# A change to a kernel

A Trainium2 kernel in raw Bass. Each change is traced through the code before it is run; then its result is given, and at the end why.

## The inputs

From the reference program:

~~~python
kernel_name = 'mk_perceiver_d1_seqx_r4_0f7a23'
~~~

The reference program's inputs, by name, type and shape:

~~~text
x: float32 [8, 64, 256]
ctx_1024: float32 [8, 1601, 256]
mask_BxSxS2_bf0: bool [8, 64, 1601]
L0_xattn_Wq: float32 [256, 256]
L0_xattn_bq: float32 [256]
L0_xattn_Wk: float32 [256, 256]
L0_xattn_bk: float32 [256]
L0_xattn_Wv: float32 [256, 256]
L0_xattn_bv: float32 [256]
L0_xattn_Wo: float32 [256, 256]
L0_xattn_bo: float32 [256]
L0_attn_Wq: float32 [16, 16, 256]
L0_attn_bq: float32 [16, 16]
L0_attn_Wk: float32 [16, 16, 256]
L0_attn_bk: float32 [16, 16]
L0_attn_Wv: float32 [16, 16, 256]
L0_attn_bv: float32 [16, 16]
L0_attn_Wo: float32 [256, 256]
L0_attn_bo: float32 [256]
L0_ffn_W_r: float32 [256, 256]
L0_ffn_W_k: float32 [256, 256]
L0_ffn_W_v: float32 [256, 256]
L0_ffn_mu_r: float32 [256]
L0_ffn_mu_k: float32 [256]
~~~

## The kernel

This version passes the check below. Parts that the changes do not touch are left out, as marked.

~~~python
import concourse.bass as bass
from concourse import mybir
from contextlib import ExitStack
F32 = mybir.dt.float32
F32R = mybir.dt.float32r
BF16 = mybir.dt.bfloat16
I32 = mybir.dt.int32
U8 = mybir.dt.uint8
ALU = mybir.AluOpType
ACT = mybir.ActivationFunctionType
AX = mybir.AxisListType
P = 128
C_ID, C_PAIR, C_HEAD, C_SIDE = 0, 128, 160, 168
CONSTS = 176
class Ring:
    def __init__(self, banks, filled, freed, per_batch=0):
        self.banks, self.filled, self.freed = banks, filled, freed
        self.n, self.turns = len(banks), per_batch // len(banks)
    def bank(self, u):
        return self.banks[u % self.n]
    def count(self, u, batch):
        return batch * self.turns + u // self.n if self.turns else u // self.n
    def wait_free(self, eng, u, batch=0):
        if u >= self.n:
            eng.wait_ge(self.freed[u % self.n], self.count(u, batch))
    def wait_filled(self, eng, u, batch=0):
        eng.wait_ge(self.filled[u % self.n], self.count(u, batch) + 1)
    def last_fills(self, us):
        last = {}
        for u in us:
            last[u % self.n] = u
        return [(n, u // self.n + 1) for n, u in last.items()]
    def wait_taken(self, eng, us, batch=0):
        for n, count in self.last_fills(us):
            eng.wait_ge(self.freed[n], batch * self.turns + count if self.turns else count)
def perceiver_layer(
    nc, x, ctx, mask, Wq, bq, Wk, bk, Wv, bv, Wo, bo,
    sWq, sbq, sWk, sbk, sWv, sbv, sWo, sbo, fWr, fWk, fWv, mu_r, mu_k, consts, out,
):
    B, LQ, D = x.shape
    LK = ctx.shape[1]
    H = 16
    DK = D // H
    DH = D // P
    G = H // 2
    PAIR = 2 * DK
    KT = -(-LK // P)
    KTAIL = LK - (KT - 1) * P
    KPAD = KT * P
    CH = 402
    NCH = 4
    KS = NCH * CH
    T = B * LQ
    TJ = T // P
    LAST = B - 1
    QSCALE = -1.0 / DK ** 0.5
    MASKED = 2.0 ** 60
    PADDED = 2.0 ** 100
    EPS = 1e-5
    RSQRT_SEED = 0x5F3759DF
    assert T % P == 0 and KS >= LK and CH % 2 == 0 and 2 * LQ == P
    PT_TILES = [range(0, 4), range(4, 7), range(7, 10), range(10, 13)]
    NV = NC = (KT + 1) // 2
    NK = DH * NCH
    SIDE = [
        [("V", 0), ("V", 1), ("V", 2)],
        [("V", 3), ("V", 4), ("V", 5)],
        [("V", 6), ("C", 0), ("C", 1), ("C", 2), ("C", 3)],
        [("C", 4), ("C", 5), ("C", 6)],
        [("K", 0), ("K", 1), ("K", 2)],
        [("K", 3), ("K", 4), ("K", 5)],
        [("K", 6), ("K", 7)],
        [],
    ]
    NW = 7
    SIDE_LAST = [
        SIDE[0],
        SIDE[1],
        [("V", 6), ("W", 0), ("W", 1), ("Y", 0)],
        [("W", 2), ("Y", 1)],
        [("W", 3), ("W", 4), ("X", 0), ("Y", 2)],
        [("W", 5), ("W", 6), ("X", 1)],
        [("X", 2), ("QK", 0)],
        [("QK", 1), ("QK", 2)],
    ]
    EARLY = TJ - 1
    def uses(side):
        order = []
        for g in range(G):
            order += [("PT", g, f) for f in range(len(PT_TILES))] + side[g]
        return {item: n for n, item in enumerate(order)}
    USE, USE_LAST = uses(SIDE), uses(SIDE_LAST)
    PER = len(USE)
    FIRST = [("X", 0), ("X", 1), ("Q", 0), ("Q", 1)] + [("C", n) for n in range(NC)] + [("K", n) for n in range(NK)]
    FUSE = {item: n for n, item in enumerate(FIRST)}
    BASE = len(FIRST)
    STAGES = ["Y", "X", "QK", "V", "S0", "S1", "T0", "T1", "O", "OT", "Y2", "X3", "F", "FV"]
    SKEW = [0, 1, 2, 2]
    TAIL = sorted(((n, j) for n in range(len(STAGES)) for j in range(TJ) if j >= EARLY or n >= 3),
                  key=lambda nj: (nj[0] + SKEW[nj[1]], nj[1]))
    TAIL = [(STAGES[n], j) for n, j in TAIL]
    TUSE = {item: n for n, item in enumerate(TAIL)}
    with ExitStack() as stack:
        def sb(name, shape, dt):
            return stack.enter_context(nc.sbuf_tensor(name, shape, dt))
        def sem(name):
            return stack.enter_context(nc.semaphore(name))
# ... lines 108 to 123 left out
        attnT = sb("attnT", [P, DH, T], F32)
        xres = sb("xres", [P, TJ, D], F32)
        cst = sb("cst", [P, CONSTS], F32)
        cols = sb("cols", [P, 2, DH], F32)
# ... lines 128 to 133 left out
        recipT = sb("recipT", [P, P], F32)
        prod = sb("prod", [P, 2, LQ], F32)
        stats = sb("stats", [P, TJ, 6], F32)
        mv = sb("mv", [P, TJ, 2], F32)
        rstd = sb("rstd", [P, TJ], F32)
        newton = sb("newton", [P, 5, TJ], F32)
        newton_bits = sb("newton_bits", [P, 1, TJ], I32)
        sbv_col = sb("sbv_col", [P, 3, DH], F32)
        sbo_row = sb("sbo_row", [P, D], F32)
# ... lines 143 to 145 left out
        head_mask = cst[:, C_HEAD:C_HEAD + H // DH]
# ... lines 147 to 152 left out
        def part(flat, at, *shape):
            size = 1
            for s in shape:
                size *= s
            v = flat[:, at:at + size]
            if len(shape) == 2:
                return v.rearrange("p (a b) -> p a b", b=shape[1])
            if len(shape) == 3:
                return v.rearrange("p (a b c) -> p a b c", b=shape[1], c=shape[2])
            return v.rearrange("p (a b c d) -> p a b c d", b=shape[1], c=shape[2], d=shape[3])
# ... lines 163 to 169 left out
        score_banks = stack.enter_context(nc.psum_tensor("score_banks", [P, NCH, 512], F32))
        ring_banks = [stack.enter_context(nc.psum_tensor(f"ring{n}", [P, 512], F32)) for n in range(3)]
        pv_bank = stack.enter_context(nc.psum_tensor("pv_bank", [P, 512], F32))
        q_dram = nc.dram_tensor("q_stacks", (B, 3 * PAIR, G, P), F32, kind="Internal").ap()
# ... lines 174 to 198 left out
        prod_ready = sem("prod_ready")
        pv_free = sem("pv_free")
        ring = Ring(ring_banks, [sem(f"filled{n}") for n in range(3)], [sem(f"freed{n}") for n in range(3)], PER)
        tail_banks = [score_banks[:, n, :] for n in range(NCH)] + [r[:, :] for r in ring_banks] + [pv_bank[:, :]]
        tring = Ring(tail_banks, [sem(f"tfilled{n}") for n in range(8)], [sem(f"tfreed{n}") for n in range(8)])
        assert PER % 3 == 0
        def use(item, last=False):
            return BASE + (USE_LAST if last else USE)[item]
        w_nat = part(flat_k, 0, NW, DH, D)
        wT6 = part(flat_c, 0, 6, DH, D)
        wT1 = sb("wT1", [P, DH, D], F32)
        def wT(n):
            return wT6[:, n] if n < 6 else wT1
        W_Q, W_K, W_V, W_O, W_FR, W_FK, W_FV = range(NW)
        HH = H // DH
        VW = DK + 1
        at_k = NW * DH * D
        xn2 = part(flat_k, at_k, TJ, D)
        xnT2 = part(flat_k, at_k + TJ * D, TJ, DH, P)
        q2T = part(flat_k, 0, TJ, DH, P)
        k2T = part(flat_k, TJ * D, TJ, DH, P)
        xrT = part(flat_k, 2 * TJ * D, TJ, DH, P)
        xkT = part(flat_p, TJ * 2 * D, TJ, DH, P)
        k2_diag = part(flat_pT, 0, 2 * DH * 2, HH, LQ)
        p2T = part(flat_pT, 2 * DH * 2 * HH * LQ, 2 * DH, 4, P)
        p2 = part(flat_p, 0, 2 * DH, HH, LQ)
        v2 = part(flat_v, 0, TJ * 2, G, 2 * VW)
        o2 = part(flat_v, TJ * 2 * G * 2 * VW, TJ, D)
        kaT, gate = xnT2, xn2
        xn2_ready = sem("xn2_ready")
        diag_ready = [sem("diag_ready0"), sem("diag_ready1")]
        ones_ready = sem("ones_ready")
        p2_ready = [sem("p2_ready0"), sem("p2_ready1")]
        xn3_ready = sem("xn3_ready")
        scaled_ready = sem("scaled_ready")
        relu_ready = sem("relu_ready")
        ka_ready = sem("ka_ready")
        sum_ready = sem("sum_ready")
        def wait_qk(eng, j):
            if j < EARLY:
                ring.wait_taken(eng, [use(("QK", j), True)], LAST)
            else:
                tring.wait_taken(eng, [TUSE["QK", j]])
        max2 = sb("max2", [P, TJ, DH, HH], F32)
        recip2 = sb("recip2", [P, TJ, H], F32)
        block = stack.enter_context(nc.Block())
        @block.sync
        def _(sp):
            sp.dma_start(xres[:, :, :], x.rearrange("(j b) q d -> (b q) j d", b=2)).then_inc(x_loaded, 16)
            sp.dma_start(cst[:, :], consts).then_inc(x_loaded, 16)
            def load_context(b):
                src = ctx[b] if type(b) is int else \
                    ctx.rearrange("b s d -> (b s d)")[bass.ds(b, LK * D)].rearrange("(s d) -> s d", d=D)
                sp.dma_start(context[:, 0:KT - 1, :],
                             src[0:(KT - 1) * P, :].rearrange("(t p) d -> p t d", p=P)).then_inc(context_loaded, 16)
                sp.dma_start(context[0:KTAIL, KT - 1, :], src[(KT - 1) * P:LK, :]).then_inc(context_loaded, 16)
            def load_mask(b):
                for h2 in range(2):
                    src = mask[b] if type(b) is int else \
                        mask.rearrange("b q s -> (b q s)")[bass.ds(b, LQ * LK)].rearrange("(q s) -> q s", s=LK)
                    sp.dma_start(mask_b[h2 * LQ:(h2 + 1) * LQ, :], src).then_inc(mask_loaded, 16)
            def load_q(b, second):
                lo = second * G // 2
                src = q_dram[b] if type(b) is int else \
                    q_dram.rearrange("b r g c -> (b r g c)")[bass.ds(b, 3 * PAIR * G * P)]\
                    .rearrange("(r g c) -> r g c", g=G, c=P)
                sp.dma_start(q_stack[:, lo:lo + G // 2, :].bitcast(F32), src[:, lo:lo + G // 2, :])\
                  .then_inc(q_second_loaded if second else q_first_loaded, 16)
            def stack_keys(half):
                for p in range(4):
                    g = 4 * half + p
                    for n, which in enumerate((0, 0, 1)):
                        sp.dma_start(k_stack[n * PAIR:(n + 1) * PAIR, g, :].bitcast(F32),
                                     keysT[p * PAIR:(p + 1) * PAIR, which, half, :])\
                          .then_inc(stacked[g], 16)
# ... lines 274 to 294 left out
            def body(b, more):
                def known(v):
                    return v if type(v) is int else sp.snap(v)
# ... lines 298 to 313 left out
                if more:
                    sp.wait_ge(ring.filled[use(("C", NC - 1)) % 3], transposed)
                    sp.nop(nofuse=True)
                    load_context(context_at)
# ... lines 318 to 333 left out
            for n, w in enumerate((sWq, sWk, sWv, sWo, fWr, fWk, fWv)):
                w = w.rearrange("h d e -> (h d) e") if len(w.shape) == 3 else w
                sp.dma_start(w_nat[:, n], w.rearrange("(t p) n -> p t n", p=P)).then_inc(tail_w_loaded, 16)
            out_t = out.rearrange("(j b) q d -> (b q) j d", b=2)
            for j in range(TJ):
                sp.wait_ge(sum_ready, j + 1)
                sp.dma_start(out_t[:, j, :], xres[:, j, :]).then_inc(out_stored, 16)
            sp.wait_ge(out_stored, 16 * TJ)
        @block.gpsimd
        def _(pool):
            for n, v in enumerate((bq, bk)):
                pool.dma_start(cols[:, n, :], v.rearrange("(t p) -> p t", p=P),
                               allow_slow_non_contiguous=True).then_inc(small_loaded, 16)
            for n in range(2):
                pool.dma_start(bv_row[:, n, :], bv.rearrange("(a n) -> a n", a=1).broadcast_to([P, D]))\
                    .then_inc(small_loaded, 16)
            pool.dma_start(bo_row[:, :], bo.rearrange("(a n) -> a n", a=1).broadcast_to([P, D])).then_inc(small_loaded, 16)
            pool.dma_start(wo[:, :, :], Wo.rearrange("(t p) n -> p t n", p=P)).then_inc(small_loaded, 16)
            for n, v in enumerate((sbq, sbk, sbv)):
                pool.dma_start(sbv_col[:, n, :], v.rearrange("h d -> (h d)").rearrange("(t p) -> p t", p=P),
                               allow_slow_non_contiguous=True)\
                    .then_inc(small_loaded, 16)
            pool.dma_start(sbo_row[:, :], sbo.rearrange("(a n) -> a n", a=1).broadcast_to([P, D]))\
                .then_inc(small_loaded, 16)
            for n, v in enumerate((mu_r, mu_k)):
                pool.dma_start(mus[:, n, 0, :], v.rearrange("(t p) -> p t", p=P),
                               allow_slow_non_contiguous=True).then_inc(small_loaded, 16)
            pool.memset(ctxT_hi[:, :, LK:KPAD].bitcast(F32), 0.0).then_inc(pads_ready, 1)
            pool.memset(ctxT_lo[:, :, LK:KPAD].bitcast(F32), 0.0).then_inc(pads_ready, 1)
            pool.memset(mask_add[:, LK:KS], PADDED).then_inc(pads_ready, 1)
            for j in range(TJ):
                if j == 0:
                    pool.wait_ge(pv_free, 2 * B + 1)
                wait_qk(pool, j)
                if j >= 2:
                    tring.wait_filled(pool, TUSE["S1", j - 2])
                for b2 in range(2):
                    nc.gpsimd.tensor_tensor(
                        k2_diag[:, (j % 2) * 4 + 2 + b2],
                        k2T[:, j, 1, b2 * LQ:(b2 + 1) * LQ].unsqueeze(1).broadcast_to([P, HH, LQ]),
                        head_mask.unsqueeze(2).broadcast_to([P, HH, LQ]), ALU.mult).then_inc(diag_ready[1], 1)
        SMALL = 16 * 12
        PADS = 3
        @block.scalar
        def _(act):
            def copy(dst, src):
                return nc.scalar.activation(dst, src, ACT.Copy)
            def context_hi(n, u, b):
                tiles = min(2, KT - 2 * n)
                width = P * tiles if n < NC - 1 else KTAIL
                ring.wait_filled(act, u, b)
                src = ring.bank(u)[:, :].rearrange("p (t k) -> p t k", t=DH)[:, :, 0:width]
                copy(ctxT_hi[:, :, 2 * n * P:2 * n * P + width], src).then_inc(hi_ready, 1)
            def keys_hi(n, u, b, first=False):
                half, c = divmod(n, NCH)
                ring.wait_filled(act, u, b)
                if c == 0 and not first:
                    for g in range(4 * half, 4 * half + 4):
                        act.wait_ge(stacked[g], (b + 1) * 48)
                nc.scalar.activation(keysT[:, 0, half, c * CH:(c + 1) * CH].bitcast(F32R), ring.bank(u)[:, 0:CH],
                                     ACT.Identity, bias=cols[:, 1, half:half + 1]).then_inc(hi_ready, 1)
            def exps(b, g):
                s = b * G + g
                act.wait_ge(masked_ready, s + 1)
                nc.scalar.activation(probs[:, g % 2, 0:KS], probs[:, g % 2, 0:KS], ACT.Exp,
                                     bias=xmin[:, g % 2:g % 2 + 1], scale=-1.0,
                                     accum_out=psums[:, g:g + 1]).then_inc(probs_ready, 1)
            def take_qk(j, bank, freed):
                for n, dst in enumerate((q2T, k2T)):
                    for half in range(DH):
                        at = (n * DH + half) * P
                        last = nc.scalar.activation(dst[:, j, half], bank[:, at:at + P], ACT.Identity,
                                                    bias=sbv_col[:, n, half:half + 1])
                last.then_inc(freed, 1)
# ... lines 408 to 416 left out
            def body(b, last):
                for g in range(G):
                    for f, tiles in enumerate(PT_TILES):
                        u = use(("PT", g, f), last)
                        ring.wait_filled(act, u, b)
                        bank = ring.bank(u)
                        done = copy(probsT[:, g % 4, tiles[0]:tiles[-1] + 1, :],
                                    bank[:, 0:len(tiles) * P].rearrange("p (t c) -> p t c", c=P))
                        if g % 4 == 3 and f == len(PT_TILES) - 1:
                            done = copy(recipT[:, :], bank[:, 3 * P:4 * P])
                        done.then_inc(ring.freed[u % 3], 1)
# ... lines 428 to 450 left out
            body(LAST, True)
            act.wait_ge(pv_free, 2 * B + 1)
            for stage, j in TAIL:
                u = TUSE[stage, j]
                if stage in ("Y", "O", "Y2", "FV"):
                    continue
                tring.wait_filled(act, u)
                bank, freed = tring.bank(u), tring.freed[u % tring.n]
                if stage == "X":
# ... lines 460 to 469 left out
                elif stage in ("S0", "S1"):
                    half = int(stage[1])
                    tring.wait_taken(act, [u])
                    rows = p2[:, (j % 2) * 2 + half]
                    nc.scalar.activation(rows, rows, ACT.Exp, scale=DK ** -0.5).then_inc(p2_ready[half], 1)
                elif stage in ("T0", "T1"):
                    if j >= 2:
                        tring.wait_filled(act, TUSE["O", j - 2])
                    copy(p2T[:, (j % 2) * 2 + int(stage[1])], bank[:, :].rearrange("p (g c) -> p g c", c=P))                        .then_inc(freed, 1)
                elif stage == "OT":
# ... lines 480 to 496 left out
        def _(dve):
            steps = [0]
            def link(ins):
                steps[0] += 1
                ins.then_inc(dve_step, 1)
                dve.wait_ge(dve_step, steps[0])
            def layernorm(tiles, dst, ready):
                j0, n = tiles[0], len(tiles)
                for j in tiles:
                    last = nc.vector.bn_stats(stats[:, j, :], xres[:, j, :])
                link(last)
                for j in tiles:
                    last = nc.vector.bn_aggr(mv[:, j, :], stats[:, j, :])
                link(last)
                v = [newton[:, i, 0:n] for i in range(3)]
                y, t, bits = newton[:, 3, 0:n], newton[:, 4, 0:n], newton_bits[:, 0, 0:n]
                link(nc.vector.tensor_scalar(v[0], mv[:, j0:j0 + n, 1], EPS, None, ALU.add))
                nc.vector.tensor_scalar(v[1], v[0], 0.25, None, ALU.mult)
                nc.vector.tensor_scalar(v[2], v[0], 0.0625, None, ALU.mult)
                link(nc.vector.tensor_scalar(bits, v[0].bitcast(I32), 1, None, ALU.logical_shift_right))
                link(nc.vector.tensor_scalar(y.bitcast(I32), bits, -1, RSQRT_SEED, ALU.mult, ALU.add))
                for i in range(3):
                    if n == 1:
                        link(nc.vector.scalar_tensor_tensor(out=t, in0=y, scalar=v[i], in1=y, op0=ALU.mult, op1=ALU.mult))
                    else:
                        link(nc.vector.tensor_tensor(t, y, y, ALU.mult))
                        link(nc.vector.tensor_tensor(t, t, v[i], ALU.mult))
                    link(nc.vector.scalar_tensor_tensor(out=y, in0=t, scalar=-3.0, in1=y, op0=ALU.add, op1=ALU.mult))
                link(nc.vector.tensor_scalar(rstd[:, j0:j0 + n], y, -0.125, None, ALU.mult))
                for j in tiles:
                    nc.vector.tensor_scalar(dst[:, j, :], xres[:, j, :], mv[:, j, 0:1], rstd[:, j:j + 1],
                                            ALU.subtract, ALU.mult).then_inc(ready, 1)
            def output_projected(j, bank, freed, wait_sum):
                nc.vector.tensor_tensor(xres[:, j, :], bank[:, 0:D], xres[:, j, :], ALU.add).then_inc(freed, 1)
                wait_sum()
                layernorm([j], xn2, xn2_ready)
                nc.vector.tensor_tensor(xres[:, j, :], xres[:, j, :], sbo_row[:, :], ALU.add)
            dve.wait_ge(x_loaded, 32)
            layernorm(range(TJ), xn, xn_ready)
            dve.wait_ge(w_loaded, 48)
            link(nc.vector.tensor_copy(wk_hi[:, :, :], w_raw[:, 1]))
            nc.vector.tensor_tensor(wk_lo[:, :, :], w_raw[:, 1], wk_hi[:, :, :], ALU.subtract).then_inc(weights_ready, 1)
            dve.wait_ge(small_loaded, SMALL)
            nc.vector.tensor_scalar(mus[:, :, 1, :], mus[:, :, 0, :], -1.0, 1.0, ALU.mult, ALU.add)
            for half in range(DH):
                u = FUSE["Q", half]
                ring.wait_filled(dve, u)
                nc.vector.tensor_scalar(qT[:, half, :], ring.bank(u)[:, :], cols[:, 0, half:half + 1], QSCALE,
                                        ALU.add, ALU.mult).then_inc(ring.freed[u % 3], 1)
            ring.wait_taken(dve, [FUSE["Q", half] for half in range(DH)])
            for h2 in range(2):
                for half in range(DH):
                    last = nc.vector.tensor_scalar(q_pair[:, half, :, h2, :],
                                                   qT[:, half, :].rearrange("p (b q) -> p b q", q=LQ),
                                                   side_mask[:, h2:h2 + 1], None, ALU.mult)
            link(last)
            flat = [v.rearrange("p a b c d -> p (a b c d)") for v in (q_pair, q_pair_hi, q_pair_lo)]
# ... lines 554 to 556 left out
            def make_mask(b):
                dve.wait_ge(mask_loaded, (b + 1) * 32)
                nc.vector.tensor_scalar(mask_add[:, 0:LK], mask_b[:, :], MASKED, None, ALU.mult).then_inc(mask_ready, 1)
                dve.wait_ge(mask_ready, b + 1)
            def context_lo(n, u, b, at):
                tiles = min(2, KT - 2 * n)
                width = P * tiles if n < NC - 1 else KTAIL
                dve.wait_ge(hi_ready, at)
                src = ring.bank(u)[:, :].rearrange("p (t k) -> p t k", t=DH)[:, :, 0:width]
                nc.vector.tensor_tensor(ctxT_lo[:, :, 2 * n * P:2 * n * P + width], src,
                                        ctxT_hi[:, :, 2 * n * P:2 * n * P + width], ALU.subtract)\
                    .then_inc(ring.freed[u % 3], 1)
            def keys_lo(n, u, b, at):
                half, c = divmod(n, NCH)
                dve.wait_ge(hi_ready, at)
                nc.vector.scalar_tensor_tensor(
                    out=keysT[:, 1, half, c * CH:(c + 1) * CH].bitcast(F32R), in0=ring.bank(u)[:, 0:CH],
                    scalar=cols[:, 1, half:half + 1], in1=keysT[:, 0, half, c * CH:(c + 1) * CH],
                    op0=ALU.add, op1=ALU.subtract).then_inc(ring.freed[u % 3], 1)
            def mask_scores(b, g):
                dve.wait_ge(scores_ready, b * G + g + 1)
                dve.nop(nofuse=True)
                nc.vector.tensor_tensor_reduce(
                    out=probs[:, g % 2, 0:KS].rearrange("p (n c) -> p n c", n=NCH),
                    in0=score_banks[:, :, 0:CH], in1=mask_add[:, :].rearrange("p (n c) -> p n c", n=NCH),
                    scale=1.0, scalar=3.0e38, op0=ALU.add, op1=ALU.min,
                    accum_out=xmin[:, g % 2:g % 2 + 1]).then_inc(masked_ready, 1)
            HI = NC + NK
# ... lines 585 to 588 left out
            for n in range(NK):
                keys_lo(n, FUSE["K", n], 0, NC + n + 1)
            for j in range(TJ):
                last = nc.vector.tensor_tensor(xres[:, j, :], xres[:, j, :], bo_row[:, :], ALU.add)
            link(last)
            nc.vector.memset(probs[:, :, KS:KPAD], 0.0).then_inc(pv_free, 1)
            dve.wait_ge(pv_free, 1)
            dve.wait_ge(pads_ready, PADS)
            make_mask(0)
            mask_scores(0, 0)
            def body(b, last):
                made = 0
                for g in range(G):
# ... lines 602 to 606 left out
                    for kind, n in (SIDE_LAST if last else SIDE)[g]:
                        u = use((kind, n), last)
                        if kind == "V":
                            ring.wait_filled(dve, u, b)
                            tiles = min(2, KT - 2 * n)
                            nc.vector.tensor_tensor(
                                values[:, 2 * n:2 * n + tiles, :],
                                ring.bank(u)[:, 0:tiles * D].rearrange("p (t d) -> p t d", d=D),
                                bv_row[:, 0:tiles, :], ALU.add).then_inc(ring.freed[u % 3], 1)
                        elif kind in "CK":
                            made += 1
                            (context_lo if kind == "C" else keys_lo)(n, u, b, (b + 1) * HI + made)
                        elif kind == "Y":
                            if n == 0:
                                dve.wait_ge(tail_w_loaded, 16 * NW)
                            ring.wait_filled(dve, u, b)
                            output_projected(n, ring.bank(u), ring.freed[u % 3], lambda: ring.wait_taken(dve, [u], b))
                    if g % 4 == 2:
                        h = 2 * b + g // 4
                        dve.wait_ge(probs_ready, b * G + g + 2)
                        nc.vector.reciprocal(precip[:, :], psums[:, g - 2:g + 2]).then_inc(recip_step, 1)
                        dve.wait_ge(recip_step, h + 1)
                        nc.vector.tensor_tensor(
                            pair_recip[:, :, :], precip[:, :].unsqueeze(2).broadcast_to([P, 4, PAIR]),
                            pair_mask.unsqueeze(1).broadcast_to([P, 4, PAIR]), ALU.mult).then_inc(pair_recip_ready, 1)
                    if g % 4 == 3:
                        h = 2 * b + g // 4
                        dve.wait_ge(pv_ready, h + 1)
                        nc.vector.tensor_tensor(prod[:, :, :].rearrange("p h q -> p (h q)"), pv_bank[:, 0:P],
                                                recipT[:, :], ALU.mult).then_inc(prod_ready, 1)
                        dve.wait_ge(prod_ready, h + 1)
                        at = b * LQ
                        dst = attnT[:, g // 4, at:at + LQ] if type(b) is int else attnT[:, g // 4, bass.ds(at, LQ)]
                        nc.vector.tensor_tensor(dst, prod[:, 0, :], prod[:, 1, :], ALU.add).then_inc(pv_free, 1)
            with dve.Fori(0, LAST) as b:
                body(b, False)
            body(LAST, True)
            ones = v2.rearrange("p b g (h d) -> p (b g) h d", h=2)[:, :, :, DK]
            nc.vector.tensor_copy(ones, pair_mask.rearrange("p (h d) -> p h d", h=2)[:, :, 0].unsqueeze(1)
                                  .broadcast_to([P, TJ * 2 * G, 2])).then_inc(ones_ready, 1)
            for stage, j in TAIL:
                if stage in ("X", "QK", "T0", "T1", "OT", "F"):
                    continue
                u = TUSE[stage, j]
                if stage != "V":
                    tring.wait_filled(dve, u)
                bank, freed = tring.bank(u), tring.freed[u % tring.n]
                if stage == "Y":
                    output_projected(j, bank, freed, lambda: tring.wait_taken(dve, [u]))
                elif stage == "V":
                    wait_qk(dve, j)
                    if j >= 2:
                        tring.wait_filled(dve, TUSE["S0", j - 2])
                    for b2 in range(2):
                        nc.vector.tensor_tensor(
                            k2_diag[:, (j % 2) * 4 + b2],
                            k2T[:, j, 0, b2 * LQ:(b2 + 1) * LQ].unsqueeze(1).broadcast_to([P, HH, LQ]),
                            head_mask.unsqueeze(2).broadcast_to([P, HH, LQ]), ALU.mult).then_inc(diag_ready[0], 1)
                elif stage in ("S0", "S1"):
                    half = int(stage[1])
                    s = bank[:, :].rearrange("p (h k) -> p h k", k=LQ)
                    link(nc.vector.tensor_reduce(max2[:, j, half, :], s, AX.X, ALU.max))
                    if j >= 2:
                        tring.wait_filled(dve, TUSE["T0" if half == 0 else "T1", j - 2])
                    nc.vector.tensor_tensor(p2[:, (j % 2) * 2 + half], s,
                                            max2[:, j, half, :].unsqueeze(2).broadcast_to([P, HH, LQ]),
                                            ALU.subtract).then_inc(freed, 1)
                elif stage == "O":
                    o = bank[:, 0:G * 2 * VW].rearrange("p (h d) -> p h d", d=VW)
                    link(nc.vector.reciprocal(recip2[:, j, :], o[:, :, DK]))
                    nc.vector.tensor_tensor(o2[:, j].rearrange("p (h d) -> p h d", d=DK), o[:, :, 0:DK],
                                            recip2[:, j, :].unsqueeze(2).broadcast_to([P, H, DK]), ALU.mult).then_inc(freed, 1)
                elif stage == "Y2":
                    nc.vector.tensor_tensor(xres[:, j, :], bank[:, 0:D], xres[:, j, :], ALU.add).then_inc(freed, 1)
                    tring.wait_taken(dve, [u])
                    layernorm([j], xn2, xn3_ready)
                elif stage == "X3":
                    dve.wait_ge(scaled_ready, j + 1)
                    for n, dst in ((0, xrT), (1, xkT)):
                        for half in range(DH):
                            mixed = dst[:, j, half].rearrange("p (b q) -> p b q", q=LQ)[:, :, 1:LQ]
                            before = bank[:, half * P:(half + 1) * P].rearrange("p (b q) -> p b q", q=LQ)[:, :, 0:LQ - 1]
                            last = nc.vector.scalar_tensor_tensor(
                                out=mixed, in0=before, scalar=mus[:, n, 1, half:half + 1], in1=mixed,
                                op0=ALU.mult, op1=ALU.add)
                    last.then_inc(freed, 1)
                elif stage == "FV":
                    tring.wait_taken(dve, [TUSE["F", j]])
                    nc.vector.scalar_tensor_tensor(out=gate[:, j], in0=gate[:, j], scalar=1.0, in1=bank[:, 0:D],
                                                   op0=ALU.add, op1=ALU.mult).then_inc(freed, 1)
                    tring.wait_taken(dve, [u])
                    nc.vector.scalar_tensor_tensor(out=xres[:, j, :], in0=gate[:, j], scalar=0.5, in1=xres[:, j, :],
                                                   op0=ALU.mult, op1=ALU.add).then_inc(sum_ready, 1)
        @block.tensor
        def _(pe):
            def transposes(dst, srcs):
                for n, src in enumerate(srcs):
                    rows, width = src.shape[0], src.shape[1]
                    last = nc.tensor.transpose(dst[0:width, n * P:n * P + rows], src, ident[0:rows, 0:rows])
                return last
            def accumulate(dst, terms):
                for n, (a, c) in enumerate(terms):
                    last = nc.tensor.matmul(dst, a, c, start=(n == 0), stop=(n == len(terms) - 1))
                return last
            def three_passes(dst, terms):
                terms = [t for ah, al, bh, bl in terms for t in ((ah, bh), (al, bh), (ah, bl))]
                for n, (a, c) in enumerate(terms):
                    last = nc.tensor.matmul(dst, a, c, start=(n == 0), stop=(n == len(terms) - 1))
                return last
            def context_transposes(n, u, b, wait):
                ring.wait_free(pe, u, b)
                if n == 0:
                    pe.wait_ge(context_loaded, wait)
                bank = ring.bank(u)
                for half in range(DH):
                    for t in range(2 * n, min(2 * n + 2, KT)):
                        rows = P if t < KT - 1 else KTAIL
                        at = half * 2 * P + (t - 2 * n) * P
                        last = nc.tensor.transpose(bank[:, at:at + rows],
                                                   context[0:rows, t, half * P:(half + 1) * P], ident[0:rows, 0:rows])
                last.then_inc(ring.filled[u % 3], 1)
            def project_keys(n, u, b, first):
                half, c = divmod(n, NCH)
                ring.wait_free(pe, u, b)
                cs = slice(half * P, (half + 1) * P)
                ks = slice(c * CH, (c + 1) * CH)
                three_passes(ring.bank(u)[:, 0:CH],
                             [(wk_hi[:, t, cs], wk_lo[:, t, cs], ctxT_hi[:, t, ks], ctxT_lo[:, t, ks])
                              for t in range(DH)]).then_inc(ring.filled[u % 3], 1)
            def project_values(n, u, b):
                ring.wait_free(pe, u, b)
                for i, t in enumerate(range(2 * n, min(2 * n + 2, KT))):
                    ks = slice(t * P, (t + 1) * P)
                    last = three_passes(ring.bank(u)[:, i * D:(i + 1) * D],
                                        [(ctxT_hi[:, d, ks], ctxT_lo[:, d, ks], wv_hi[:, d, :], wv_lo[:, d, :])
                                         for d in range(DH)])
                last.then_inc(ring.filled[u % 3], 1)
            def project_output(j, bank, w):
                return accumulate(bank[:, 0:D], [(attnT[:, t, j * P:(j + 1) * P], w[:, t, :]) for t in range(DH)])
            def transpose_tokens(j, bank):
                return transposes(bank, [xn2[:, j, half * P:(half + 1) * P] for half in range(DH)])
            def project_qk(j, bank):
                for n, w in enumerate((W_Q, W_K)):
                    for half in range(DH):
                        at = (n * DH + half) * P
                        last = accumulate(bank[:, at:at + P], [(wT(w)[:, t, half * P:(half + 1) * P], xnT2[:, j, t])
                                                               for t in range(DH)])
                return last
            def scores(b, g):
                if type(b) is not int or b * G + g > 0:
                    pe.wait_ge(masked_ready, b * G + g)
                if g % 4 == 0:
                    pe.wait_ge(q_second_loaded if g else q_first_loaded, (b + 1) * 16)
                pe.wait_ge(stacked[g], (b + 1) * 48)
                for c in range(NCH):
                    last = nc.tensor.matmul(score_banks[:, c, 0:CH], q_stack[:, g, :],
                                            k_stack[:, g, c * CH:(c + 1) * CH], start=True, stop=True)
                last.then_inc(scores_ready, 1)
            for half in range(DH):
                u = FUSE["X", half]
                pe.wait_ge(xn_ready, TJ)
                transposes(ring.bank(u), [xn[:, j, half * P:(half + 1) * P] for j in range(TJ)])\
                    .then_inc(ring.filled[u % 3], 1)
# ... lines 770 to 787 left out
            def body(b, last_batch):
                for g in range(G):
# ... lines 790 to 802 left out
                    for kind, n in (SIDE_LAST if last_batch else SIDE)[g]:
# ... lines 804 to 821 left out
                        elif kind == "X":
                            ring.wait_free(pe, u, b)
                            pe.wait_ge(xn2_ready, n + 1)
                            transpose_tokens(n, ring.bank(u)).then_inc(ring.filled[u % 3], 1)
                        elif kind == "QK":
                            ring.wait_taken(pe, [use((k, m), True) for k, m in (("X", n), ("W", NW - 1))], b)
                            ring.wait_free(pe, u, b)
                            project_qk(n, ring.bank(u)).then_inc(ring.filled[u % 3], 1)
                        else:
                            if n == 0:
                                ring.wait_taken(pe, [use(("C", m)) for m in range(NC)], b)
                            project_keys(n, u, b, False)
                    if g % 4 == 3:
                        need = [use(("PT", i, f), last_batch) for i in range(g - 3, g + 1) for f in range(len(PT_TILES))]
                        if g == 3:
                            need = [use(("V", n), last_batch) for n in range(NV)] + need
                        pe.wait_ge(pv_free, 2 * b + g // 4 + 1)
                        ring.wait_taken(pe, need, b)
                        for t in range(KT):
# ... lines 841 to 848 left out
            body(LAST, True)
            ring.wait_taken(pe, [use(("PT", G - 1, f), True) for f in range(len(PT_TILES))] + [use(("QK", EARLY - 1), True)], LAST)
            pe.wait_ge(masked_ready, B * G)
            pe.wait_ge(pv_free, 2 * B + 1)
            for stage, j in TAIL:
                u = TUSE[stage, j]
                tring.wait_free(pe, u)
                bank = tring.bank(u)
                if stage == "Y":
                    last = project_output(j, bank, wo)
                elif stage == "X":
                    pe.wait_ge(xn2_ready, j + 1)
                    last = transpose_tokens(j, bank)
                elif stage == "QK":
                    tring.wait_taken(pe, [TUSE["X", j]])
                    last = project_qk(j, bank)
                elif stage == "V":
                    for b2 in range(2):
                        for t in range(DH):
                            for h2 in range(2):
                                last = nc.tensor.matmul(bank[h2 * LQ:(h2 + 1) * LQ, b2 * D:(b2 + 1) * D],
                                                        xnT2[:, j, t, b2 * LQ:(b2 + 1) * LQ], wT(W_V)[:, t, :],
                                                        start=(t == 0), stop=(t == DH - 1), skip_group_check=True)
                elif stage in ("S0", "S1"):
                    half = int(stage[1])
                    wait_qk(pe, j)
                    pe.wait_ge(diag_ready[half], 2 * j + 2)
                    for b2 in range(2):
                        last = nc.tensor.matmul(bank[b2 * LQ:(b2 + 1) * LQ, :], q2T[:, j, half, b2 * LQ:(b2 + 1) * LQ],
                                                k2_diag[:, (j % 2) * 4 + half * 2 + b2].rearrange("p h k -> p (h k)"),
                                                start=True, stop=True)
                elif stage in ("T0", "T1"):
                    half = int(stage[1])
                    pe.wait_ge(p2_ready[half], j + 1)
                    flat = p2[:, (j % 2) * 2 + half].rearrange("p h k -> p (h k)")
                    last = transposes(bank, [flat[:, i * P:(i + 1) * P] for i in range(4)])
                elif stage == "O":
                    tring.wait_taken(pe, [TUSE[s, j] for s in ("V", "T0", "T1")])
                    if j == 0:
                        pe.wait_ge(ones_ready, 1)
                    for g in range(G):
                        for b2 in range(2):
                            last = nc.tensor.matmul(bank[b2 * LQ:(b2 + 1) * LQ, g * 2 * VW:(g + 1) * 2 * VW],
                                                    p2T[:, (j % 2) * 2 + g // 4, g % 4, b2 * LQ:(b2 + 1) * LQ],
                                                    v2[:, 2 * j + b2, g, :], start=True, stop=True, skip_group_check=True)
                elif stage == "OT":
                    tring.wait_taken(pe, [TUSE["O", j]])
                    last = transposes(bank, [o2[:, j, half * P:(half + 1) * P] for half in range(DH)])
                elif stage == "Y2":
                    tring.wait_taken(pe, [TUSE["OT", j]])
                    last = project_output(j, bank, wT(W_O))
                elif stage == "X3":
                    pe.wait_ge(xn3_ready, j + 1)
                    last = transpose_tokens(j, bank)
                elif stage == "F":
                    tring.wait_taken(pe, [TUSE["X3", j]])
                    for half in range(DH):
                        accumulate(bank[:, half * P:(half + 1) * P],
                                   [(wT(W_FK)[:, t, half * P:(half + 1) * P], xkT[:, j, t]) for t in range(DH)])
                    last = accumulate(bank[:, D:2 * D], [(xrT[:, j, t], wT(W_FR)[:, t, :]) for t in range(DH)])
                else:
                    pe.wait_ge(ka_ready, j + 1)
                    last = accumulate(bank[:, 0:D], [(kaT[:, j, t], wT(W_FV)[:, t, :]) for t in range(DH)])
                last.then_inc(tring.filled[u % tring.n], 1)
_INS = ["x", "ctx_1024", "mask_BxSxS2_bf0",
        "L0_xattn_Wq", "L0_xattn_bq", "L0_xattn_Wk", "L0_xattn_bk", "L0_xattn_Wv", "L0_xattn_bv",
# ... lines 915 to 918 left out
def shape_constants(np):
    c = np.zeros((P, CONSTS), np.float32)
    row = np.arange(P)
    c[:, C_ID:C_ID + P] = np.eye(P, dtype=np.float32)
    c[:, C_PAIR:C_PAIR + 32] = (row[:, None] // 64) == (np.arange(32)[None, :] // 16)
    c[:, C_HEAD:C_HEAD + 8] = (row[:, None] // 16) == np.arange(8)[None, :]
    c[:, C_SIDE:C_SIDE + 2] = (row[:, None] // 16) % 2 == np.arange(2)[None, :]
    return c
def kernel(**inputs):
# ... lines 928 to 933 left out
    for name in _INS:
        a = _np.ascontiguousarray(inputs[name])
        arrays[f"in_{name}_dram"] = a
        args.append(nc.dram_tensor(f"in_{name}_dram", a.shape, _mybir.dt.from_np(a.dtype), kind="ExternalInput").ap())
    a = shape_constants(_np)
    arrays["in_consts_dram"] = a
    args.append(nc.dram_tensor("in_consts_dram", a.shape, _mybir.dt.from_np(a.dtype), kind="ExternalInput").ap())
    args.append(nc.dram_tensor("out_0_dram", (8, 64, 256), _mybir.dt.float32, kind="ExternalOutput").ap())
# ... lines 942 to 945 left out
~~~

## The check

Each version is built for the chip and then run in the instruction-level simulator with its race detector on. The run must end, and the outputs must be finite and agree with the reference within bounds. A version can fail by a data race, a semaphore race, a deadlock, NaN or inf, wrong values, a read of memory that it has not written, or a refusal by the build. The simulator fills memory that was never written with NaN and refuses most reads of bytes that still belong to an earlier tile. The race detector takes semaphore waits and drains, with what follows from them, as order. Queue order serves between TensorE's matmuls and transposes, except in the row-tile case below; on another engine it does not order a compute instruction's write after an earlier compute instruction's read, whatever the distance. It also counts as data races, when nothing orders them, two engines on one PSUM bank and 32-partition quadrant, reads included; two matmuls from different row tiles of one tiling mode into one bank and quadrant; and two Pool instructions in which different Q7 cores both read or both write the same 16 partitions, the cores being counted from each operand's start partition. A wait on an engine's compute instruction covers its earlier compute instructions. Most reads of SBUF or PSUM bytes last written under another tensor's name are refused, padding included.

## Change 1, to the kernel above

~~~diff
--- before.py
+++ after.py
@@ -76,13 +76,14 @@
     SIDE_LAST = [
         SIDE[0],
         SIDE[1],
-        [("V", 6), ("W", 0), ("W", 1), ("Y", 0)],
-        [("W", 2), ("Y", 1)],
-        [("W", 3), ("W", 4), ("X", 0), ("Y", 2)],
-        [("W", 5), ("W", 6), ("X", 1)],
+        [("V", 6), ("W", 0), ("W", 1)],
+        [("Y", 0), ("Y", 1), ("Y", 2), ("W", 2)],
+        [("W", 3), ("W", 4), ("W", 5)],
+        [("W", 6), ("X", 0), ("X", 1)],
         [("X", 2), ("QK", 0)],
         [("QK", 1), ("QK", 2)],
     ]
+    DIAG_BY_VECTOR = 0
     EARLY = TJ - 1
     def uses(side):
         order = []
@@ -226,8 +227,10 @@
         o2 = part(flat_v, TJ * 2 * G * 2 * VW, TJ, D)
         kaT, gate = xnT2, xn2
         xn2_ready = sem("xn2_ready")
-        diag_ready = [sem("diag_ready0"), sem("diag_ready1")]
+        diag_by_vector = sem("diag_by_vector")
+        diag_by_pool = sem("diag_by_pool")
         ones_ready = sem("ones_ready")
+        bias_added = sem("bias_added")
         p2_ready = [sem("p2_ready0"), sem("p2_ready1")]
         xn3_ready = sem("xn3_ready")
         scaled_ready = sem("scaled_ready")
@@ -239,6 +242,12 @@
                 ring.wait_taken(eng, [use(("QK", j), True)], LAST)
             else:
                 tring.wait_taken(eng, [TUSE["QK", j]])
+        def wait_diag(eng, half, j):
+            if half == 0 and j < DIAG_BY_VECTOR:
+                eng.wait_ge(diag_by_vector, 2 * j + 2)
+            else:
+                halves = [(i, h) for i in range(TJ) for h in range(DH) if h or i >= DIAG_BY_VECTOR]
+                eng.wait_ge(diag_by_pool, 2 * halves.index((j, half)) + 2)
         max2 = sb("max2", [P, TJ, DH, HH], F32)
         recip2 = sb("recip2", [P, TJ, H], F32)
         block = stack.enter_context(nc.Block())
@@ -361,17 +370,26 @@
             pool.memset(ctxT_hi[:, :, LK:KPAD].bitcast(F32), 0.0).then_inc(pads_ready, 1)
             pool.memset(ctxT_lo[:, :, LK:KPAD].bitcast(F32), 0.0).then_inc(pads_ready, 1)
             pool.memset(mask_add[:, LK:KS], PADDED).then_inc(pads_ready, 1)
+            def add_bias(j):
+                pool.wait_ge(xn2_ready, j + 1)
+                nc.gpsimd.tensor_tensor(xres[:, j, :], xres[:, j, :], sbo_row[:, :], ALU.add).then_inc(bias_added, 1)
+            for j in range(EARLY):
+                add_bias(j)
+            pool.wait_ge(pv_free, 2 * B + 1)
             for j in range(TJ):
-                if j == 0:
-                    pool.wait_ge(pv_free, 2 * B + 1)
-                wait_qk(pool, j)
-                if j >= 2:
-                    tring.wait_filled(pool, TUSE["S1", j - 2])
-                for b2 in range(2):
-                    nc.gpsimd.tensor_tensor(
-                        k2_diag[:, (j % 2) * 4 + 2 + b2],
-                        k2T[:, j, 1, b2 * LQ:(b2 + 1) * LQ].unsqueeze(1).broadcast_to([P, HH, LQ]),
-                        head_mask.unsqueeze(2).broadcast_to([P, HH, LQ]), ALU.mult).then_inc(diag_ready[1], 1)
+                for half in range(DH):
+                    if half == 0 and j < DIAG_BY_VECTOR:
+                        continue
+                    wait_qk(pool, j)
+                    if j >= 2:
+                        tring.wait_filled(pool, TUSE[("S0", "S1")[half], j - 2])
+                    for b2 in range(2):
+                        nc.gpsimd.tensor_tensor(
+                            k2_diag[:, (j % 2) * 4 + half * 2 + b2],
+                            k2T[:, j, half, b2 * LQ:(b2 + 1) * LQ].unsqueeze(1).broadcast_to([P, HH, LQ]),
+                            head_mask.unsqueeze(2).broadcast_to([P, HH, LQ]), ALU.mult).then_inc(diag_by_pool, 1)
+                if j == 1:
+                    add_bias(TJ - 1)
         SMALL = 16 * 12
         PADS = 3
         @block.scalar
@@ -526,11 +544,8 @@
                 for j in tiles:
                     nc.vector.tensor_scalar(dst[:, j, :], xres[:, j, :], mv[:, j, 0:1], rstd[:, j:j + 1],
                                             ALU.subtract, ALU.mult).then_inc(ready, 1)
-            def output_projected(j, bank, freed, wait_sum):
+            def add_projection(j, bank, freed):
                 nc.vector.tensor_tensor(xres[:, j, :], bank[:, 0:D], xres[:, j, :], ALU.add).then_inc(freed, 1)
-                wait_sum()
-                layernorm([j], xn2, xn2_ready)
-                nc.vector.tensor_tensor(xres[:, j, :], xres[:, j, :], sbo_row[:, :], ALU.add)
             dve.wait_ge(x_loaded, 32)
             layernorm(range(TJ), xn, xn_ready)
             dve.wait_ge(w_loaded, 48)
@@ -620,7 +635,10 @@
                             if n == 0:
                                 dve.wait_ge(tail_w_loaded, 16 * NW)
                             ring.wait_filled(dve, u, b)
-                            output_projected(n, ring.bank(u), ring.freed[u % 3], lambda: ring.wait_taken(dve, [u], b))
+                            add_projection(n, ring.bank(u), ring.freed[u % 3])
+                            if n == EARLY - 1:
+                                ring.wait_taken(dve, [use(("Y", j), last) for j in range(EARLY)], b)
+                                layernorm(range(EARLY), xn2, xn2_ready)
                     if g % 4 == 2:
                         h = 2 * b + g // 4
                         dve.wait_ge(probs_ready, b * G + g + 2)
@@ -652,8 +670,12 @@
                     tring.wait_filled(dve, u)
                 bank, freed = tring.bank(u), tring.freed[u % tring.n]
                 if stage == "Y":
-                    output_projected(j, bank, freed, lambda: tring.wait_taken(dve, [u]))
+                    add_projection(j, bank, freed)
+                    tring.wait_taken(dve, [u])
+                    layernorm([j], xn2, xn2_ready)
                 elif stage == "V":
+                    if j >= DIAG_BY_VECTOR:
+                        continue
                     wait_qk(dve, j)
                     if j >= 2:
                         tring.wait_filled(dve, TUSE["S0", j - 2])
@@ -661,7 +683,7 @@
                         nc.vector.tensor_tensor(
                             k2_diag[:, (j % 2) * 4 + b2],
                             k2T[:, j, 0, b2 * LQ:(b2 + 1) * LQ].unsqueeze(1).broadcast_to([P, HH, LQ]),
-                            head_mask.unsqueeze(2).broadcast_to([P, HH, LQ]), ALU.mult).then_inc(diag_ready[0], 1)
+                            head_mask.unsqueeze(2).broadcast_to([P, HH, LQ]), ALU.mult).then_inc(diag_by_vector, 1)
                 elif stage in ("S0", "S1"):
                     half = int(stage[1])
                     s = bank[:, :].rearrange("p (h k) -> p h k", k=LQ)
@@ -677,7 +699,8 @@
                     nc.vector.tensor_tensor(o2[:, j].rearrange("p (h d) -> p h d", d=DK), o[:, :, 0:DK],
                                             recip2[:, j, :].unsqueeze(2).broadcast_to([P, H, DK]), ALU.mult).then_inc(freed, 1)
                 elif stage == "Y2":
-                    nc.vector.tensor_tensor(xres[:, j, :], bank[:, 0:D], xres[:, j, :], ALU.add).then_inc(freed, 1)
+                    dve.wait_ge(bias_added, j + 1)
+                    add_projection(j, bank, freed)
                     tring.wait_taken(dve, [u])
                     layernorm([j], xn2, xn3_ready)
                 elif stage == "X3":
@@ -872,7 +895,7 @@
                 elif stage in ("S0", "S1"):
                     half = int(stage[1])
                     wait_qk(pe, j)
-                    pe.wait_ge(diag_ready[half], 2 * j + 2)
+                    wait_diag(pe, half, j)
                     for b2 in range(2):
                         last = nc.tensor.matmul(bank[b2 * LQ:(b2 + 1) * LQ, :], q2T[:, j, half, b2 * LQ:(b2 + 1) * LQ],
                                                 k2_diag[:, (j % 2) * 4 + half * 2 + b2].rearrange("p h k -> p (h k)"),
~~~

### Trace

1. The hunks in order.
   - `SIDE_LAST` reorders the W, Y and X uses of the three ring banks in the last batch. `DIAG_BY_VECTOR = 0` is added.
   - Semaphores: `diag_ready[0..1]` go; `diag_by_vector`, `diag_by_pool` and `bias_added` come.
   - `wait_diag` is new and chooses PE's wait.
   - Pool gets `add_bias(j)` on `xres`/`sbo_row`, and writes both halves of `k2_diag`.
   - DVE's `output_projected` becomes `add_projection`. The early layernorms merge into one over three tiles of `xres` into `xn2`.
   - Tail Y is written out. Tail V skips on DVE. Y2 waits on `bias_added`. PE's S0/S1 call `wait_diag`.

2. Sizes. B=8, LQ=64, so T=512, TJ=4, EARLY=3. The old last schedule has 3+3+4+2+4+3+2+2=23 side uses; the new one has 3+3+3+4+3+3+2+2=23. `PER` comes from `SIDE`: 32+22=54, 18 turns per bank, unchanged. The items are still 7 V, 7 W, 3 Y, 3 X and 3 QK, so no lookup fails.

3. New numbers before adding `BASE`=19: V6 18, W0 19, W1 20, Y0 25, Y1 26, Y2 27, W2 28, W3 33, W4 34, W5 35, W6 40, X0 41, X1 42, X2 47, QK0 48, QK1 53, QK2 54. `last_fills` keeps the last listed use of a bank, not the largest. Does any list now hide a later use behind an earlier one? QK lists X n, then W6. Residues mod 3 are W6 1, X0 2, X1 0, X2 2, so none shares W6's bank. DVE's new list 25, 26, 27 has three different banks. The PV lists at g=3 end in PT 21 to 24, above V6 at 18. These hold.

4. PE's wait before the tail lists PT 49 to 52 and QK2 54. QK1 at 53 shares its bank with 50, so its own count is not listed. Is its bank reused too soon? QK1 is drained by `take_qk` on ACT before QK2, and the wait on QK2's freed count covers ACT's earlier instructions. This closes.

5. Can the reordered ring deadlock? In g=3 PE fills Y0, Y1, Y2, W2. DVE takes Y0 after `tail_w_loaded >= 112`, then Y1 and Y2, each freed by its own add. The merged layernorm waits only on DVE's own three frees. PE reaches X0 in g=5, long after Y2 in g=3, and waits `xn2_ready >= 1`. In the old order Y2 was in g=4 and X2 in g=6; now Y2 is in g=3, so tile 2 is ready sooner relative to X1. PE's Y and W branches and SP's tail-load waits are left out. Tile 2 needs only batches 4 and 5, which are finished before the last batch. No printed cycle forms.

6. Merged layernorm, `range(3)`. `bn_stats` reads `xres` 0..2 after the wait on all three frees. Then `j0=0, n=3`, and `newton[:, i, 0:3]` takes the `tensor_tensor` branch, with `t`, `y`, `v[i]` all [128,3]. Each dependent result goes through `link`. The unlinked `v[1]` and `v[2]` precede a linked shift, whose wait covers them. The old readers of `rstd` and `mv` in the first layernorm are covered by many later DVE waits. Three outputs raise `xn2_ready` by one each, giving 3; tail tile 3 makes it 4. This agrees with PE's `j + 1`.

7. `add_bias(j)` on Pool writes `xres[:, j]`. Could DVE still be reading it? The increment number j+1 of `xn2_ready` sits on DVE's last read of tile j, and it covers the earlier `bn_stats`. The next DVE access to that tile is Y2, now preceded by `dve.wait_ge(bias_added, j + 1)`. Pool adds in the order 0, 1, 2, 3, so count j+1 means tile j. On Pool, starting after an earlier instruction is no barrier between cores, but each add touches another tile from partition 0, so no core reads what another wrote. PSUM is not touched.

8. Is `sbo_row` loaded when Pool reads it? Pool has no `small_loaded` wait. DVE waits `small_loaded >= SMALL`, all 192, before anything that raises `xn2_ready`; Pool's wait inherits that. `head_mask` in `cst` is covered the same way by `x_loaded >= 32`.

9. Pool's diagonals. It first passes `pv_free >= 17`, the last PV evacuation, so PE's reads of `probsT` under the same flat buffer are over. For j=0 and 1, `wait_qk` waits for ACT's QK copies. Order is (0,0),(0,1),(1,0),(1,1), `add_bias(3)`, (2,0) and so on, two increments each. `wait_diag` asks 2*(2j+half)+2: S0/0 gets 2, S1/0 4, S0/1 6, S0/2 10, S1/3 16. Pool's totals after those pairs are the same numbers.

10. Reuse of `k2_diag` at j=2, half 0: block 0 was read by S0/0, and Pool waits filled S0/0. For half 1 it waits S1/0. At j=3 it waits S0/1 and S1/1. `(j % 2) * 4 + half * 2 + b2` gives 0..7 with no crossing. All Pool outputs start at partition 0, so core ownership agrees.

11. Tail deadlock? Sorted uses: Y3 0, V0 1, X3 2, S0/0 3, V1 4, QK3 5, S1/0 6, S0/1 7, V2 8, V3 9, T0/0 10, S1/1 11, S0/2 12, S0/3 13, T1/0 14, T0/1 15, S1/2 16, S1/3 17. `add_bias(3)` waits `xn2_ready` 4, raised by DVE at Y3, use 0, which does not wait on Pool. S0/2 needs S0/0 filled (3). S0/3 needs S1/0 (6), S0/1 (7) and QK3 taken (5). S1/3 needs S1/1 (11). All precede their consumers. Y2/0 comes far later and needs only `bias_added` 1.

12. With V skipped, DVE loses `wait_qk` and the S0 j-2 wait. Does a later DVE write lean on them? S0/S1 writes to `p2` still follow `tring.wait_filled`, and PE fills S0 only after `wait_qk(pe, j)` and the pre-tail waits. The p2 reuse wait on T0/T1 stays. V's bank is not freed by the removed block: its increments went to `diag_ready[0]`, not `freed`. For Y2's rewrite of `xn2`, the filled wait follows PE's X read.

13. Values. The bias is added after normalization and before Y2's projection, as before. `k2T[:, j, half]` with `head_mask` gives the same products. `diag_by_vector` has no increment, but `j < 0` never selects its wait. The semaphore total grows by one; the full count is left out. SBUF does not grow.

14. The riskiest access is Pool's in-place add on `xres[:, j]` against DVE. It is closed by `xn2_ready` before and `bias_added` after. Pool's half-0 diagonal reuse is closed by the filled wait on S0 j-2. The left-out Y/W/X branches remain the only uncertainty, and the forecast is a pass.

Verdict before the run: it passes the check (chance of passing: 88 in 100).

### Result

The version passed the check.

## Why change 1 passed

A near version failed with a semaphore race:

~~~text
SemaphoreRace: PE (I-2663) waits for semaphore $157 diag_ready0 >= 4, which can be met by Pool (I-319) (incremented it to 3), Pool (I-320) (incremented it to 4) and also by DVE (I-1223) (incremented it to 5), DVE (I-1224) (incremented it to 6): on hardware the wait may pass after either.
~~~

From that version to this one:

~~~diff
--- before.py
+++ after.py
@@ -84,5 +84,5 @@
         [("QK", 1), ("QK", 2)],
     ]
-    DIAG_BY_VECTOR = 2
+    DIAG_BY_VECTOR = 0
     EARLY = TJ - 1
     def uses(side):
@@ -228,5 +228,6 @@
         kaT, gate = xnT2, xn2
         xn2_ready = sem("xn2_ready")
-        diag_ready = [sem("diag_ready0"), sem("diag_ready1")]
+        diag_by_vector = sem("diag_by_vector")
+        diag_by_pool = sem("diag_by_pool")
         ones_ready = sem("ones_ready")
         bias_added = sem("bias_added")
@@ -242,4 +243,10 @@
             else:
                 tring.wait_taken(eng, [TUSE["QK", j]])
+        def wait_diag(eng, half, j):
+            if half == 0 and j < DIAG_BY_VECTOR:
+                eng.wait_ge(diag_by_vector, 2 * j + 2)
+            else:
+                halves = [(i, h) for i in range(TJ) for h in range(DH) if h or i >= DIAG_BY_VECTOR]
+                eng.wait_ge(diag_by_pool, 2 * halves.index((j, half)) + 2)
         max2 = sb("max2", [P, TJ, DH, HH], F32)
         recip2 = sb("recip2", [P, TJ, H], F32)
@@ -381,5 +388,5 @@
                             k2_diag[:, (j % 2) * 4 + half * 2 + b2],
                             k2T[:, j, half, b2 * LQ:(b2 + 1) * LQ].unsqueeze(1).broadcast_to([P, HH, LQ]),
-                            head_mask.unsqueeze(2).broadcast_to([P, HH, LQ]), ALU.mult).then_inc(diag_ready[half], 1)
+                            head_mask.unsqueeze(2).broadcast_to([P, HH, LQ]), ALU.mult).then_inc(diag_by_pool, 1)
                 if j == 1:
                     add_bias(TJ - 1)
@@ -677,5 +684,5 @@
                             k2_diag[:, (j % 2) * 4 + b2],
                             k2T[:, j, 0, b2 * LQ:(b2 + 1) * LQ].unsqueeze(1).broadcast_to([P, HH, LQ]),
-                            head_mask.unsqueeze(2).broadcast_to([P, HH, LQ]), ALU.mult).then_inc(diag_ready[0], 1)
+                            head_mask.unsqueeze(2).broadcast_to([P, HH, LQ]), ALU.mult).then_inc(diag_by_vector, 1)
                 elif stage in ("S0", "S1"):
                     half = int(stage[1])
@@ -889,5 +896,5 @@
                     half = int(stage[1])
                     wait_qk(pe, j)
-                    pe.wait_ge(diag_ready[half], 2 * j + 2)
+                    wait_diag(pe, half, j)
                     for b2 in range(2):
                         last = nc.tensor.matmul(bank[b2 * LQ:(b2 + 1) * LQ, :], q2T[:, j, half, b2 * LQ:(b2 + 1) * LQ],
~~~

The easiest place to break was the count that releases PE's S0 and S1 matmuls, since it says which `k2_diag` blocks exist.

In the near version `DIAG_BY_VECTOR = 2`. DVE raised `diag_ready[0]` for tiles 0 and 1, and Pool raised it for tiles 2 and 3. PE's wait for tile 1 asks 2*1+2 = 4. Pool's half-0 work on tile 2 waits for QK 2 and for `TUSE["S0", 0]` filled, and `add_bias(3)` before it waits for `xn2_ready` 4; these waits need DVE's tile 0 pair and not its tile 1 pair. Pool can thus bring the count to 3 and 4 while DVE's pair gives 5 and 6, as the message lists. PE could then read tile 1's blocks 4 and 5 before DVE wrote them.

Here every half goes through Pool's `.then_inc(diag_by_pool, 1)`. `wait_diag` asks `2 * halves.index((j, half)) + 2`: 2, 4, 6, 8, 10, 12, 14, 16, in Pool's issue order. `diag_by_vector` is neither raised nor waited on.

The rule comes from the message: an increment that a wait does not count, and that can meet it in place of one that it counts, must be ordered after that wait or after the increments that it counts. By the code, either the split semaphores or the constant 0 alone would remove this race; neither alone was run.

On a chip. No chip run of this version is shown, and a pass in the simulator leaves that open.

The trace in hindsight. Steps 9 and 13 decided it: the first matches Pool's counts 2, 4, 6, 10 and 16 to PE's waits, the second finds `diag_by_vector` without increments. Neither states the rule that an uncounted increment which can meet the wait in place of a counted one, and is ordered neither after the wait nor after the counted increments, is the hazard, and step 14 ranks the `xres` add as riskiest instead.

Recounted and right: 23 side uses in both lists, `PER` 54, `BASE` 19, the tail uses 0 to 17, `SMALL` 192, `pv_free` 17.

Step 5 (W and Y branches, tail loads) and step 9 ("under the same flat buffer", whose views are partly unprinted) rested on left-out lines. The pass settles these for the checker only.

To carry over. When a change moves part of a producer's work to another engine, list every engine that increments each semaphore and check whether a later tile's increment can meet an earlier tile's wait; where it can, use one counter per engine, with thresholds recounted in that engine's issue order.
